# A change to a kernel

A Trainium2 kernel in raw Bass. Each change is traced through the code before it is run; then its result is given, and at the end why.

## The inputs

The reference program's inputs, by name, type and shape:

~~~text
L0_attn_x: float32 [8, 512, 256]
L0_attn_log_A_real: float32 [256, 64]
L0_attn_A_imag: float32 [256, 64]
L0_attn_C_re: float32 [256, 64]
L0_attn_C_im: float32 [256, 64]
L0_attn_log_dt: float32 [256]
L0_attn_D: float32 [256]
L0_attn_ln_w: float32 [256]
L0_attn_ln_b: float32 [256]
L0_ffn_ln_g: float32 [256]
L0_ffn_ln_b: float32 [256]
L0_ffn_rW: float32 [256, 8]
L0_ffn_rb: float32 [8]
L0_ffn_W1: float32 [8, 256, 512]
L0_ffn_b1: float32 [8, 512]
L0_ffn_W2: float32 [8, 512, 256]
L0_ffn_b2: float32 [8, 256]
~~~

## The kernel

This version passes the check below. Parts that the changes do not touch are left out, as marked.

~~~python
import concourse.bass as bass
from concourse import mybir
from concourse.alu_op_type import AluOpType as ALU
F32 = mybir.dt.float32
F32R = mybir.dt.float32r
BF16 = mybir.dt.bfloat16
I32 = mybir.dt.int32
U32 = mybir.dt.uint32
ACT = mybir.ActivationFunctionType
AX = mybir.AxisListType
P = 128
B, T, H, N = 8, 512, 256, 64
E, F = 8, 512
EPS = 1e-5
KT = T // P
QN, PN = 32, 16
SLOTS = QN + 2 * PN
REGION = B * T + P
LAG = 3
TILES = 2 * B * T // P + E - 1
# ... lines 21 to 26 stand in the diff
    def __init__(self, eng, sem):
        self.eng, self.sem, self.n = eng, sem, 0
    def inc(self, ins):
        ins.then_inc(self.sem, 1)
# ... lines 31 to 36 stand in the diff
    def sem(name):
        if name not in sems:
            sems[name] = nc.alloc_semaphore(name)
        return sems[name]
    def at(name, shape, dt, off):
        return nc.alloc_sbuf_tensor_at(name, shape, dt, offset=BASE + off)
# ... lines 43 to 52 stand in the diff
    it = at("it", [P, 2, KT, 2 * P], F32, o0 + 20 * KB)
    yf = [at(f"yf{i}", [P, 2, KT, H], F32, o0 + (28 + 8 * i) * KB) for i in range(2)]
# ... lines 55 to 57 left out
    r = at("r", [P, 4, H], F32, o0 + 54 * KB)
    o = at("o", [P, 4, H], F32, o0 + 58 * KB)
# ... lines 60 to 66 stand in the diff
    sm = at("sm", [P, 8, 2, N], F32, o0 + 62 * KB)
    quant = at("quant", [P, 4, 2, 2, N], F32, o0 + 66 * KB)
# ... lines 69 to 75 stand in the diff
    sc = at("sc", [P, SLOTS], F32, c0 + 1024)
    so = at("so", [P, SLOTS], F32, c0 + 1280)
    dtv = at("dtv", [P, 2, 2], F32, c0 + 1536)
    st = at("st", [P, 4, 4, 6], F32, c0 + 5568)
    mv = [at(f"mv{i}", [P, 4, 2], F32, c0 + 1664 + 32 * i) for i in range(4)]
    sd = at("sd", [P, 4, 4], F32, c0 + 1792)
    eps = at("eps", [P, 2], F32, c0 + 1856)
# ... lines 83 to 89 stand in the diff
    oh = at("oh", [P, 2, 4, E], F32, c0 + 2464)
    mask = at("mask", [P, 4, E], BF16, c0 + 2720)
# ... lines 92 to 94 left out
    posf = at("posf", [P, 4, E], F32, c0 + 2880)
    prod = at("prod", [P, 2, 4, E], F32, c0 + 3008)
# ... lines 97 to 140 stand in the diff
    fw = [[bank(2 * i + c).rearrange("p (k h) -> p k h", k=2) for c in range(2)] for i in range(2)]
    iv = [bank(4 + c) for c in range(2)]
    tp = [bank(6), bank(7)]
# ... lines 144 to 146 left out
    ps_y = [bank(5 + i)[:, 0:H] for i in range(2)]
# ... lines 148 to 155 stand in the diff
    def hn(a):
# ... lines 157 to 160 left out
    def gate(eng):
        eng.sem_inc(sem(f"gate_{eng.engine.name}"), 1)
    class Row:
        def __init__(self, n, k):
            self.b, self.live, self.par = n + k, 0 <= n + k < B, (n + k) % 2
        def first(self, n=1):
            return self.b < n
# ... lines 168 to 175 left out
    def load_expert(eng, e):
        eng.dma_start(w_raw[e][:, 0:1024].rearrange("p (k f) -> p k f", k=2),
# ... lines 178 to 183 stand in the diff
        return isinstance(t, int) and t < n
    with nc.Block() as block:
        @block.sync
        def _(sp):
# ... lines 188 to 191 left out
            sp.dma_start(dtv[:, 0, :], ldt.rearrange("(t p) -> p t", p=P),
                         allow_slow_non_contiguous=True).then_inc(sem("in_modes"), 16)
            sp.dma_start(sc[:, :], slot_scale).then_inc(sem("in_modes"), 16)
# ... lines 195 to 201 stand in the diff
            sp.dma_start(d_rep[:, :], rep(d_skip)).then_inc(sem("in_small"), 16)
            sp.dma_start(lwb[:, 0, :], rep(ln_w)).then_inc(sem("in_small"), 16)
            sp.dma_start(lwb[:, 1, :], rep(ln_b)).then_inc(sem("in_small"), 16)
            sp.dma_start(gb[:, 0, :], ffn_g.rearrange("(t p) -> p t", p=P),
                         allow_slow_non_contiguous=True).then_inc(sem("in_small"), 16)
# ... lines 207 to 213 stand in the diff
                    sp.dma_start(k_dram[j], k_sb[32 * j:32 * j + PN, :]).then_inc(sem(f"k_out{ht}"), 16)
                sp.wait_ge(sem(f"k_out{ht}"), 32)
                for j in (2 * ht, 2 * ht + 1):
# ... lines 217 to 275 stand in the diff
            act.wait_ge(sem("in_modes"), 128)
# ... lines 277 to 279 left out
            nc.scalar.activation(sm[:, 1], quant[:, 1, :, 0, :], ACT.Tanh, scale=0.5).then_inc(sem("k_tanh"), 1)
            act.wait_ge(sem("k_half"), 1)
            nc.scalar.activation(sm[:, 4:6], sm[:, 2:4], ACT.Sin, scale=TURN).then_inc(sem("k_trig"), 1)
            for ht in range(2):
# ... lines 284 to 286 left out
                for g, (lo, hi, src) in enumerate(((QN + PN, SLOTS, QN), (QN, QN + PN, QN), (0, QN, 0))):
                    last = nc.scalar.activation(v[:, lo:hi], v[:, src:src + hi - lo], ACT.Identity,
                                                bias=so[:, lo:lo + 1])
# ... lines 290 to 309 left out
            def split_high(e):
                act.wait_ge(sem(f"in_w{e}"), 32)
                nc.scalar.copy(ws[:, e, 0], w_raw[e][:, :]).then_inc(sem("w_high"), 1)
            def step(n):
# ... lines 314 to 318 left out
                if tail.live:
                    act.wait_ge(sem("zt_mm"), tail.b + 1)
                    if not tail.first():
                        act.wait_ge(sem("lg_mm"), tail.b)
                    for k in range(2):
                        nc.scalar.activation(zt[:, k, :], tp[k], ACT.Identity, bias=gb[:, 1, k:k + 1],
                                             scale=gb[:, 0, k:k + 1]).then_inc(sem("zt_ready"), 1)
                if cur.live:
                    sigma(cur, 1)
                    act.wait_ge(sem("st_o"), cur.b + 1)
                    if not cur.first():
                        act.wait_ge(sem("x1_ready"), cur.b)
                    for k in range(4):
# ... lines 332 to 343 stand in the diff
                    sigma(mid, 3)
                    act.wait_ge(sem("st_x1"), mid.b + 1)
# ... lines 346 to 367 stand in the diff
                    act.wait_ge(sem("tz_mm"), t + 1)
                    if not early(t):
                        act.wait_ge(sem("z_split"), t)
                    for k in range(2):
                        last = nc.scalar.activation(z_f[:, k], ps_z[q][:, k], ACT.Identity, bias=gb[:, 1, k:k + 1],
                                                    scale=gb[:, 0, k:k + 1])
                    last.then_inc(sem("zf_ready"), 1)
                t, q = i, par
                if live(t):
                    act.wait_ge(sem("th_mm"), t + 1)
                    if not early(t, 2):
                        act.wait_ge(sem("l2_mm"), t - 1)
                    nc.scalar.copy(h_hl[q][:, 0], ps_t[q]).then_inc(sem("h_high"), 1)
                t, q = i + 1, 1 - par
                if live(t):
                    act.wait_ge(sem("hb_ready"), t + 1)
                    if not early(t, 2):
# ... lines 385 to 418 stand in the diff
            V = nc.vector
            def do(ins):
                seq.inc(ins)
                seq.wait()
            def stats(src, slot):
                for k in range(4):
                    last = V.bn_stats(st[:, slot, k, :], src(k))
                do(last)
                for k in range(4):
                    last = V.bn_aggr(mv[slot][:, k, :], st[:, slot, k, :])
                last.then_inc(sem(f"var{slot}"), 1)
            V.memset(eps[:, 0:1], EPS)
            V.memset(eps[:, 1:2], EPS * EPS).then_inc(sem("one"), 1)
# ... lines 432 to 492 left out
            for ht in range(2):
# ... lines 494 to 507 left out
                do(V.tensor_tensor(kr[:, G0:G1], kr[:, G0:G1], wide(2), ALU.mult))
# ... lines 509 to 524 stand in the diff
                if not row.first():
                    dve.wait_ge(sem("yf_ready"), 2 * n - 2)
                if not row.first(2):
                    dve.wait_ge(sem("inv_mm"), row.b - 1)
# ... lines 529 to 533 left out
                V.tensor_tensor(tmp[u][:, 1], im, kf[:, 0, ks], ALU.mult).then_inc(sem("mult_done"), 1)
            def inverse(row, slot):
                dve.wait_ge(sem(f"sd{slot}"), row.b + 1)
                return V.reciprocal(rs[:, slot, 0:4], sd[:, slot, :])
            def split_low(e):
# ... lines 539 to 550 stand in the diff
                    last = V.tensor_tensor(oh[:, c], iota8[:, 0].unsqueeze(1).to_broadcast([P, 4, E]),
# ... lines 552 to 554 left out
            def place(row):
                dve.wait_ge(sem("rank_mm"), row.b + 1)
# ... lines 557 to 563 left out
                V.tensor_copy(carry_b[:, :], carry[:, :]).then_inc(sem("carry_ready"), 1)
# ... lines 565 to 571 stand in the diff
                if cur.live:
                    dve.wait_ge(sem("s_copied"), cur.b + 1)
                    c = iv[0].rearrange("p (j h) -> p j h", j=2)
                    V.tensor_tensor(r[:, 0:2], c, s_sb[:, :, :], ALU.add)
                    V.tensor_tensor(r[:, 2:4], c, s_sb[:, :, :], ALU.subtract).then_inc(sem("r_ready"), 1)
# ... lines 577 to 583 stand in the diff
                    do(inverse(cur, 2))
# ... lines 585 to 588 left out
                    dve.wait_ge(sem("o_norm"), cur.b + 1)
# ... lines 590 to 596 left out
                if new.live:
                    do(inverse(new, 0))
# ... lines 599 to 605 stand in the diff
                    do(inverse(cur, 1))
                    V.scalar_tensor_tensor(rs[:, 1, 4:8], mv[1][:, :, 0], -1.0, rs[:, 1, 0:4], ALU.mult,
                                           ALU.mult).then_inc(sem("st_o"), 1)
                if nxt.live:
# ... lines 610 to 616 stand in the diff
                    if not mid.first():
                        dve.wait_ge(sem("zn_ready"), mid.b)
                    do(inverse(mid, 3))
# ... lines 620 to 625 stand in the diff
            steps(step)
# ... lines 627 to 661 stand in the diff
            do(V.reciprocal(rsm[:, 0], rsm[:, 0]))
# ... lines 663 to 672 left out
            for c in range(2):
# ... lines 674 to 683 stand in the diff
                    V.tensor_copy(z_hl[q][:, 0], z_f[:, :, :]).then_inc(sem("z_high"), 1)
# ... lines 685 to 701 left out
                if live(t):
                    e = dve.value_load(tab[0:1, 1, bass.ds(t, 1)], min_val=0, max_val=E - 1)
# ... lines 704 to 723 stand in the diff
                for k in range(4):
                    last = V.bn_aggr(mvm[par][:, k, :], st[:, par, k, :])
                last.then_inc(sem("m_var"), 1)
            def scale(b, par):
                dve.wait_ge(sem("m_sd"), b + 1)
                V.reciprocal(rm[:, par, 1, :], rm[:, par, 0, :]).then_inc(sem("m_inv"), 1)
# ... lines 730 to 751 stand in the diff
# ... lines 752 to 767 left out
                pool.wait_ge(sem("mult_done"), n + 1)
# ... lines 769 to 773 left out
            def step(n):
                new, nxt, cur, tail = (Row(n, k) for k in (2, 1, -1, -LAG))
                if nxt.live:
                    combine(nxt, 0)
                if new.live:
                    pool.wait_ge(sem("xn_ready"), new.b + 1)
                    if not new.first(2):
                        pool.wait_ge(sem("fwd_mm"), 2 * (new.b - 1))
                    G.tensor_tensor(pm[new.par][:, 0], xn[:, 0:2], xn[:, 2:4], ALU.add).then_inc(sem("pm_ready"), 1)
                    G.tensor_tensor(pm[new.par][:, 1], xn[:, 0:2], xn[:, 2:4], ALU.subtract).then_inc(sem("pm_ready"), 1)
                if nxt.live:
# ... lines 785 to 791 stand in the diff
                    for c in range(2):
                        for k in range(4):
                            pool.indirect_dma_start(
# ... lines 795 to 835 stand in the diff
# ... lines 836 to 868 left out
                    pe.wait_ge(sem("mult_done"), n - 1)
# ... lines 870 to 885 left out
                    last.then_inc(sem("inv_mm"), 1)
            def step(n):
                nxt, cur, tail = Row(n, 1), Row(n, 0), Row(n, -LAG)
                if nxt.live:
                    fwd(nxt, 0)
                if tail.live:
                    pe.wait_ge(sem("zn_ready"), tail.b + 1)
                    if not tail.first():
                        pe.wait_ge(sem("pos_ready"), tail.b)
# ... lines 895 to 898 left out
                if nxt.live:
# ... lines 900 to 915 stand in the diff
                    pe.wait_ge(sem("mask_ready"), tail.b + 1)
# ... lines 917 to 970 left out
                    last.then_inc(sem("l2_mm"), 1)
            pe.wait_ge(sem("tab_ready"), 1)
# ... lines 973 to 975 left out
def consts():
# ... lines 977 to 988 left out
    scale = np.broadcast_to(s, (P, SLOTS))
# ... lines 990 to 993 left out
# ... lines 994 to 1000 stand in the diff
# ... lines 1001 to 1014 left out
        args.append(nc.dram_tensor(name, given[name].shape, mybir.dt.from_np(given[name].dtype), kind="ExternalInput").ap())
# ... lines 1016 to 1020 left out
~~~

## The check

Each version is built for the chip and then run in the instruction-level simulator with its race detector on. The run must end, and the outputs must be finite and agree with the reference within bounds. A version can fail by a data race, a semaphore race, a deadlock, NaN or inf, wrong values, a read of memory that it has not written, or a refusal by the build. The simulator fills memory that was never written with NaN and refuses most reads of bytes that still belong to an earlier tile.

## Change 1, to the kernel above

~~~diff
--- before.py
+++ after.py
@@ -21,6 +21,8 @@
 ROWS = E * REGION + E * P
 ROUND = 12582912.0
 TURN = 6.283185
+W = H + 2
+TRASH = 2 * B * T
 KB = 1024
 BASE = 16512
 class Seq:
@@ -31,6 +33,7 @@
         self.n += 1
     def wait(self):
         self.eng.wait_ge(self.sem, self.n)
+TAB = E * E + 2 * (TILES + 1)
 def program(nc, x, fwd_tab, inv_tab, lag_tab, slot_scale, slot_off, ident_in, upper_in, tile_tab, lar, aim, cre, cim,
             ldt, d_skip, ln_w, ln_b, ffn_g, ffn_b, r_w, r_b, w1, b1, w2, b2, out, dbg=None):
     sems = {}
@@ -43,10 +46,10 @@
     v = at("v", [P, SLOTS, P], F32, 0)
     kr = at("kr", [P, SLOTS, P], F32, 32 * KB)
     mag = at("mag", [P, QN + PN, P], F32, 64 * KB)
-    zn = [at(f"zn{i}", [P, 4, H], F32, (80 + 4 * i) * KB) for i in range(2)]
-    xs = at("xs", [P, B, 4, H], F32, 88 * KB)
-    kf = at("kf", [P, 2, KT, H], F32, 120 * KB)
-    o0 = 128 * KB
+    xs = [at(f"xs{b}", [P, 4, H], F32, k * KB) for b, k in enumerate((88, 92, 80, 84, 96, 100, 112, 116))]
+    kf = at("kf", [P, 2, KT, H], F32, 104 * KB)
+    zn = [at(f"zn{i}", [P, 4, W], F32, 120 * KB + 4 * i * 4 * W) for i in range(2)]
+    o0 = 128 * KB + 64
     xn = at("xn", [P, 4, H], F32, o0)
     pm = [at(f"pm{i}", [P, 2, 2, H], F32, o0 + (4 + 4 * i) * KB) for i in range(2)]
     ft = at("ft", [P, 2, 2, T], F32, o0 + 12 * KB)
@@ -60,7 +63,6 @@
     dl = at("dl", [P, 4, H], F32, o0 + 62 * KB)
     zt = at("zt", [P, 2, T], F32, o0 + 66 * KB)
     lwb = at("lwb", [P, 2, H], F32, o0 + 70 * KB)
-    lg = at("lg", [E, T], F32, o0 + 72 * KB)
     k_sb = at("k_sb", [P, 64 * QN], F32, o0 + 44 * KB)
     kh = at("kh", [P, 2, T], F32, o0 + 54 * KB)
     k_t = at("k_t", [P, KT, H], F32, o0 + 58 * KB)
@@ -69,7 +71,7 @@
     sm2 = at("sm2", [P, 14, 2, N], F32, 64 * KB)
     qt = at("qt", [P, 4, H], F32, o0 + 0 * KB)
     raw = at("raw", [P, 4, 2, N], F32, o0 + 4 * KB)
-    c0 = o0 + 74 * KB
+    c0 = o0 + 73 * KB
     ident = at("ident", [P, P], F32, c0)
     upper = at("upper", [P, 2, P], BF16, c0 + 512)
     upper_f = at("upper_f", [P, 2, P], F32, o0 + 58 * KB)
@@ -83,7 +85,7 @@
     rs = at("rs", [P, 4, 8], F32, c0 + 1920)
     gb = at("gb", [P, 2, 2], F32, c0 + 2048)
     rw_sb = at("rw_sb", [P, 2, E], F32, c0 + 2080)
-    rb_sb = at("rb_sb", [E, 8], F32, c0 + 2144)
+    rb_sb = at("rb_sb", [P, E], F32, c0 + 2144)
     mx = at("mx", [P, 4, 8], F32, c0 + 2176)
     mi = at("mi", [P, 4, 8], U32, c0 + 2304)
     mif = at("mif", [P, 2, 4], F32, c0 + 2432)
@@ -97,44 +99,44 @@
     posr = at("posr", [P, 2, 4], F32, c0 + 3264)
     pos = [at(f"pos{i}", [P, 2, 4], U32, c0 + 3296 + 32 * i) for i in range(2)]
     iota8 = at("iota8", [P, 2, E], F32, c0 + 3360)
-    pos_all = at("pos_all", [P, B, 2, 4], F32, c0 + 3424)
+    lgs = at("lgs", [P, 4, E], F32, c0 + 3424)
+    tok = at("tok", [P, B, 4], F32, c0 + 3552)
     stat1 = at("stat1", [P, B, 2, 4], F32, c0 + 3680)
     mx_all = at("mx_all", [P, B, 4, E], F32, c0 + 3936)
     tab = at("tab", [1, 2, TILES + 1], I32, c0 + 4960)
+    d_rep = at("d_rep", [P, H], F32, o0 + 72 * KB)
+    tab_e = at("tab_e", [P, TILES + 1], F32, c0 + 5952)
+    dest = at("dest", [P, TILES + 1], U32, c0 + 6240)
+    dst = [at(f"dst{i}", [P, 1], U32, c0 + 6528 + 32 * i) for i in range(2)]
+    flag = at("flag", [P, 1], F32, c0 + 6592)
     ws = at("ws", [P, E, 2, 2048], F32R, 0)
     w_raw = [at(f"w_raw{e}", [P, 2048], F32, (16 * e + 8) * KB) for e in range(E)]
-    b1r = at("b1r", [P, E, F], F32, o0)
+    x1m = at("x1m", [P, B, 4, H], F32, 112 * KB + 64)
     b2r = at("b2r", [P, E, H], F32, o0 + 16 * KB)
-    z_in = [at(f"z_in{i}", [P, H], F32, o0 + (24 + i) * KB) for i in range(2)]
-    z_f = at("z_f", [P, 2, P], F32, o0 + 26 * KB)
-    z_hl = [at(f"z_hl{i}", [P, 2, 2, P], F32R, o0 + (27 + 2 * i) * KB) for i in range(2)]
-    hb = at("hb", [P, F], F32, o0 + 31 * KB)
-    hg = [at(f"hg{i}", [P, F], F32, o0 + (33 + 2 * i) * KB) for i in range(2)]
-    h_hl = [at(f"h_hl{i}", [P, 2, 4, P], F32R, o0 + (37 + 4 * i) * KB) for i in range(2)]
-    y_sb = [at(f"y_sb{i}", [P, H], F32, o0 + (45 + i) * KB) for i in range(2)]
-    ya = [at(f"ya{i}", [P, 2, 4, H], F32, o0 + 8 * i * KB) for i in range(2)]
-    x1s = [at(f"x1s{i}", [P, 4, H], F32, (4 * i) * KB) for i in range(2)]
-    acc = [at(f"acc{i}", [P, 4, H], F32, (8 + 4 * i) * KB) for i in range(2)]
-    fin = [at(f"fin{i}", [P, 4, H], F32, (16 + 4 * i) * KB) for i in range(2)]
-    m0 = o0 + 47 * KB
+    z_in = [at(f"z_in{i}", [P, W], F32, o0 + 24 * KB + 1056 * i) for i in range(2)]
+    z_f = at("z_f", [P, 2, P], F32, o0 + 27 * KB)
+    z_hl = [at(f"z_hl{i}", [P, 2, 2, P], F32R, o0 + (28 + 2 * i) * KB) for i in range(2)]
+    hb = at("hb", [P, F], F32, o0 + 32 * KB)
+    hg = [at(f"hg{i}", [P, F], F32, o0 + (34 + 2 * i) * KB) for i in range(2)]
+    h_hl = [at(f"h_hl{i}", [P, 2, 4, P], F32R, o0 + (38 + 4 * i) * KB) for i in range(2)]
+    y_sb = [at(f"y_sb{i}", [P, H], F32, o0 + (46 + i) * KB) for i in range(2)]
+    m0 = o0 + 48 * KB
     cnt = at("cnt", [P, 8, E], F32, m0)
     tri = at("tri", [P, E, E], F32, m0 + 256)
-    cmp_t = at("cmp_t", [1, TILES + 1, E], F32, m0 + KB)
-    cmp_n = at("cmp_n", [1, TILES + 1, E], F32, m0 + 4 * KB)
-    tf = at("tf", [1, 6, TILES + 1], F32, m0 + 7 * KB)
-    iot = at("iot", [P, 2, TILES + 1], F32, m0 + 9 * KB)
-    zpad = at("zpad", [P, E, H], F32, m0 + 10 * KB)
-    padf = at("padf", [P, E], F32, m0 + 18 * KB)
-    y_shift = at("y_shift", [P, B * 2 * 4], F32, m0 + 18 * KB + 128)
-    padi = at("padi", [P, E], U32, m0 + 18 * KB + 32)
-    pcol = at("pcol", [P, 1], F32, m0 + 18 * KB + 64)
-    wsm = at("wsm", [P, B, 4, E], F32, m0 + 19 * KB)
-    y_cmp = at("y_cmp", [P, B * 2 * 4, E], F32, o0 + 71 * KB)
-    wgt = at("wgt", [P, 4, B, 4], F32, m0 + 20 * KB)
-    rsm = at("rsm", [P, 4, B, 4], F32, m0 + 21 * KB)
-    rm = at("rm", [P, 2, 4, 4], F32, m0 + 22 * KB)
-    mvm = [at(f"mvm{i}", [P, 4, 2], F32, m0 + 23 * KB + 32 * i) for i in range(2)]
-    d_rep = at("d_rep", [P, H], F32, o0 + 73 * KB)
+    padi = at("padi", [1, E], I32, m0 + 512)
+    rm = at("rm", [P, 2, 4, 4], F32, m0 + 576)
+    mvm = [at(f"mvm{i}", [P, 4, 2], F32, m0 + 704 + 32 * i) for i in range(2)]
+    wsm = at("wsm", [P, B, 4, E], F32, m0 + KB)
+    wgt = at("wgt", [P, 4, B, 4], F32, m0 + 2 * KB)
+    rsm = at("rsm", [P, 4, B, 4], F32, m0 + 2 * KB + 512)
+    zpad = at("zpad", [P, W], F32, m0 + 3 * KB)
+    b1r = at("b1r", [P, E, F], F32, m0 + 9 * KB)
+    cmp_t = at("cmp_t", [P, TILES + 1, E], F32, o0)
+    cmp_n = at("cmp_n", [P, TILES + 1, E], F32, o0 + 3 * KB)
+    tf = at("tf", [P, 3, TILES + 1], F32, o0 + 6 * KB)
+    iot = at("iot", [P, 2, TILES + 1], F32, o0 + 7 * KB)
+    ya = at("ya", [P, B, 2, 4, H], F32, 0)
+    acc = at("acc", [P, B, 4, H], F32, 64 * KB)
     psum = nc.alloc_psum_tensor("psum", [P, 8 * 512], F32)
     def bank(n, w=1):
         return psum[:, 512 * n:512 * (n + w)]
@@ -148,8 +150,8 @@
     def w_at(e, c, at_, n):
         return ws[:, bass.ds(e, 1), c, at_:at_ + n].rearrange("p a n -> p (a n)")
     k_dram = nc.dram_tensor("k_dram", [4, PN, 64 * QN], F32, kind="Internal").ap()
-    z_rows = nc.dram_tensor("z_rows", [ROWS, H], F32, kind="Internal").ap()
-    y_rows = nc.dram_tensor("y_rows", [TILES * P, H], F32, kind="Internal").ap()
+    z_rows = nc.dram_tensor("z_rows", [ROWS, W], F32, kind="Internal").ap()
+    y_rows = nc.dram_tensor("y_rows", [TRASH + P, H], F32, kind="Internal").ap()
     x1_dram = nc.dram_tensor("x1_dram", [P, B, 4, H], F32, kind="Internal").ap()
     def rep(a, parts=P):
         return bass.AP(a.tensor, a.offset, [[0, parts]] + [list(q) for q in a.ap])
@@ -178,6 +180,8 @@
                       w1[e].rearrange("(k p) f -> p k f", p=P)).then_inc(sem(f"in_w{e}"), 16)
         eng.dma_start(w_raw[e][:, 1024:2048].rearrange("p (k f) -> p k f", k=4),
                       w2[e].rearrange("(k p) f -> p k f", p=P)).then_inc(sem(f"in_w{e}"), 16)
+    def back(n):
+        return n * -1 + (B - 1)
     def live(t):
         return not isinstance(t, int) or 0 <= t < TILES
     def early(t, n=1):
@@ -195,7 +199,8 @@
             sp.dma_start(so[:, :], slot_off).then_inc(sem("in_modes"), 16)
             sp.dma_start(ident[:, :], ident_in).then_inc(sem("in_modes"), 16)
             sp.dma_start(upper_f[:, :, :], upper_in).then_inc(sem("in_upper"), 16)
-            sp.dma_start(xs[:, :, :, :], x).then_inc(sem("in_x"), 16)
+            for b in (0, 1, 4, 5, 6, 7):
+                sp.dma_start(xs[b][:, :, :], x[:, b]).then_inc(sem("in_x"), 16)
             sp.dma_start(lag[:, :, :, :], lag_tab).then_inc(sem("in_lag"), 16)
             sp.dma_start(ft[:, :, :, :], fwd_tab).then_inc(sem("in_tab"), 16)
             sp.dma_start(it[:, :, :, :], inv_tab).then_inc(sem("in_tab"), 16)
@@ -207,7 +212,8 @@
             sp.dma_start(gb[:, 1, :], ffn_b.rearrange("(t p) -> p t", p=P),
                          allow_slow_non_contiguous=True).then_inc(sem("in_small"), 16)
             sp.dma_start(rw_sb[:, :, :], r_w.rearrange("(t p) e -> p t e", p=P)).then_inc(sem("in_small"), 16)
-            sp.dma_start(rb_sb[:, 0:1], r_b.rearrange("(e a) -> e a", a=1)).then_inc(sem("in_small"), 16)
+            sp.dma_start(rb_sb[:, :], rep(r_b)).then_inc(sem("in_small"), 16)
+            sp.dma_start(tok[:, :, :], tile_tab[:, TAB:].rearrange("p (b k) -> p b k", b=B)).then_inc(sem("in_small"), 16)
             for ht in range(2):
                 sp.wait_ge(sem("k_evac"), 2 * ht + 2)
                 for j in (2 * ht, 2 * ht + 1):
@@ -217,59 +223,70 @@
                     sp.dma_start(kh[64 * (j % 2):64 * (j % 2) + 64, ht, :].rearrange("h (p q) -> h p q", p=PN),
                                  k_dram[j].rearrange("p (h q) -> h p q", q=QN)).then_inc(sem(f"k_in{ht}"), 16)
             sp.wait_ge(sem("k_mm"), 2)
+            for b in (2, 3):
+                sp.dma_start(xs[b][:, :, :], x[:, b]).then_inc(sem("in_x2"), 16)
             for e in range(5):
                 load_expert(sp, e)
-            for b in range(B):
-                sp.wait_ge(sem("x1_ready"), b + 1)
-                sp.dma_start(x1_dram[:, b], xs[:, b]).then_inc(sem("x1_stored"), 16)
-            sp.wait_ge(sem("x1_stored"), 16 * B)
-            sp.wait_ge(sem("c_done"), 1)
+            def store_x1(lo, hi):
+                for b in range(lo, hi):
+                    sp.wait_ge(sem("x1_ready"), b + 1)
+                    sp.dma_start(x1_dram[:, b], xs[b][:, :, :]).then_inc(sem("x1_stored"), 16)
+                sp.wait_ge(sem("x1_stored"), 16 * hi)
+            store_x1(0, 4)
+            sp.wait_ge(sem("zn_ready"), 4)
+            load_expert(sp, 5)
+            store_x1(4, 6)
+            sp.wait_ge(sem("zn_ready"), 6)
+            sp.wait_ge(sem("mult_done"), 2 * B)
+            load_expert(sp, 6)
+            sp.wait_ge(sem("inv_mm"), B)
+            for e in range(E):
+                sp.dma_start(b2r[:, e], rep(b2[e])).then_inc(sem("in_b"), 16)
+            store_x1(6, 8)
+            sp.wait_ge(sem("zn_ready"), B)
             sp.dma_start(tri[:, :, :], tile_tab[:, 0:E * E].rearrange("p (a b) -> p a b", a=E)).then_inc(sem("in_e"), 16)
-            sp.dma_start(iot[:, :, :], tile_tab[:, E * E:E * E + 2 * (TILES + 1)].rearrange("p (a b) -> p a b", a=2)).then_inc(sem("in_e"), 16)
-            sp.dma_start(pcol[:, :], tile_tab[:, E * E + 2 * (TILES + 1):],
-                         allow_slow_non_contiguous=True).then_inc(sem("in_e"), 16)
+            sp.dma_start(iot[:, :, :], tile_tab[:, E * E:TAB].rearrange("p (a b) -> p a b", a=2)).then_inc(sem("in_e"), 16)
+            sp.wait_ge(sem("lg_mm"), B)
+            for e in range(E):
+                sp.dma_start(b1r[:, e], rep(b1[e])).then_inc(sem("in_b"), 16)
             for par in range(2):
                 sp.wait_ge(sem(f"scattered{par}"), 64 * B)
-            for e in range(5, E):
-                load_expert(sp, e)
+            load_expert(sp, 7)
+            sp.wait_ge(sem("pad_set"), 1)
             for e in range(E):
-                sp.dma_start(b1r[:, e], rep(b1[e])).then_inc(sem("in_b"), 16)
-                sp.dma_start(b2r[:, e], rep(b2[e])).then_inc(sem("in_b"), 16)
-            sp.wait_ge(sem("zpad_set"), 1)
-            sp.dma_start(z_rows[E * REGION:ROWS, :].rearrange("(p e) h -> p e h", p=P), zpad[:, :, :]).then_inc(sem("tail_rows"), 16)
+                row = sp.value_load(padi[0:1, e:e + 1], min_val=0, max_val=ROWS - P)
+                sp.dma_start(z_rows[bass.ds(row, P), :], zpad[:, :]).then_inc(sem("pads"), 16)
+            sp.dma_start(z_rows[E * REGION:ROWS, :].rearrange("(e p) h -> p e h", p=P),
+                         zpad[:, :].unsqueeze(1).to_broadcast([P, E, W])).then_inc(sem("pads"), 16)
             def load_z(t, par):
                 row = sp.value_load(tab[0:1, 0, bass.ds(t, 1)], min_val=0, max_val=ROWS - P)
                 if not (isinstance(t, int) and t < 2):
                     sp.wait_ge(sem("tz_mm"), t - 1)
+                    sp.wait_ge(sem("dest_ready"), t - 1)
                 sp.dma_start(z_in[par][:, :], z_rows[bass.ds(row, P), :]).then_inc(sem(f"z_in{par}"), 16)
             sp.wait_ge(sem("tab_ready"), 1)
-            sp.wait_ge(sem("tail_rows"), 16)
-            sp.wait_ge(sem("pads"), 16 * E)
+            sp.wait_ge(sem("pads"), 16 * E + 16)
             load_z(0, 0)
             load_z(1, 1)
+            sp.dma_start(x1m[:, 4:8], x1_dram[:, 4:8]).then_inc(sem("x1_in"), 16)
             with sp.Fori(0, (TILES - 3) // 2) as j:
                 load_z(j * 2 + 2, 0)
                 load_z(j * 2 + 3, 1)
             load_z(TILES - 1, 0)
-            def move(b, par):
-                if not (isinstance(b, int) and b < 2):
-                    sp.wait_ge(sem("m_out"), b - 1)
-                sp.dma_start(x1s[par][:, :, :], x1_dram[:, bass.ds(b, 1)].rearrange("p a k h -> p (a k) h")).then_inc(sem(f"x1_in{par}"), 16)
-            def store(b, par):
-                sp.wait_ge(sem("m_out"), b + 1)
-                sp.dma_start(out[:, bass.ds(b, 1)].rearrange("p a k h -> p (a k) h"), fin[par][:, :, :]).then_inc(sem(f"stored{par}"), 16)
             sp.wait_ge(sem("l2_mm"), TILES)
-            move(0, 0)
-            move(1, 1)
-            with sp.Fori(0, B // 2 - 1) as j:
-                store(j * 2, 0)
-                move(j * 2 + 2, 0)
-                store(j * 2 + 1, 1)
-                move(j * 2 + 3, 1)
-            store(B - 2, 0)
-            store(B - 1, 1)
-            for par in range(2):
-                sp.wait_ge(sem(f"stored{par}"), 16 * (B // 2))
+            sp.wait_ge(sem("x1_in"), 16)
+            sp.dma_start(x1m[:, 0:4], x1_dram[:, 0:4]).then_inc(sem("x1_in"), 16)
+            sp.wait_ge(sem("y_out0"), 16 * ((TILES + 1) // 2))
+            sp.wait_ge(sem("y_out1"), 16 * (TILES // 2))
+            y_tok = y_rows[0:TRASH, :].rearrange("(c p b k) h -> p b c (k h)", c=2, b=B, k=4)
+            for n in range(B):
+                if n >= 2:
+                    sp.wait_ge(sem(f"y_in{n % 2}"), 16 * (n // 2))
+                sp.dma_start(ya[:, n].rearrange("p c k h -> p c (k h)"), y_tok[:, B - 1 - n]).then_inc(sem(f"y_in{n % 2}"), 16)
+            for n in range(B):
+                sp.wait_ge(sem("m_out"), n + 1)
+                sp.dma_start(out[:, B - 1 - n], acc[:, n]).then_inc(sem("stored"), 16)
+            sp.wait_ge(sem("stored"), 16 * B)
         @block.scalar
         def _(act):
             seq = Seq(act, sem("act_seq"))
@@ -332,12 +349,6 @@
                         last = nc.scalar.activation(dl[:, k], o[:, k], ACT.Identity, bias=rs[:, 1, 4 + k:5 + k],
                                                     scale=rs[:, 1, k:k + 1])
                     last.then_inc(sem("dl_ready"), 1)
-                if tail.live:
-                    act.wait_ge(sem("lg_mm"), tail.b + 1)
-                    if not tail.first():
-                        act.wait_ge(sem("lt_mm"), tail.b)
-                    nc.scalar.activation(lg[:, :], tp[0][0:E, :], ACT.Identity,
-                                         bias=rb_sb[:, 0:1]).then_inc(sem("lg_ready"), 1)
                 if 0 <= n < 5:
                     split_high(n)
                 if mid.live:
@@ -346,22 +357,23 @@
                     if not mid.first(2):
                         act.wait_ge(sem(f"scattered{mid.par}"), 64 * (mid.b - mid.par))
                     for k in range(4):
-                        last = nc.scalar.activation(zn[mid.par][:, k], xs[:, mid.b, k],
+                        last = nc.scalar.activation(zn[mid.par][:, k, 0:H], xs[mid.b][:, k],
                                                     ACT.Identity, bias=rs[:, 3, 4 + k:5 + k], scale=rs[:, 3, k:k + 1])
                     last.then_inc(sem("zn_ready"), 1)
+                if n in (7, 9):
+                    split_high(5 + (n - 7) // 2)
                 if inv.live:
                     act.wait_ge(sem("inv_mm"), inv.b + 1)
                     if not inv.first():
                         act.wait_ge(sem("r_ready"), inv.b)
                     nc.scalar.copy(s_sb[:, :, :], iv[1].rearrange("p (j h) -> p j h", j=2)).then_inc(sem("s_copied"), 1)
-            act.wait_ge(sem("in_small"), 112)
+            act.wait_ge(sem("in_small"), 128)
             steps(step)
-            act.wait_ge(sem("c_done"), 1)
+            act.wait_ge(sem("pad_set"), 1)
             nc.scalar.activation(rsm[:, 0], stat1[:, :, 1, :], ACT.Sqrt, bias=eps[:, 0:1]).then_inc(sem("rsm_sd"), 1)
-            for e in range(5, E):
-                split_high(e)
             act.wait_ge(sem("wsm_sub"), 1)
             nc.scalar.activation(wsm[:, :, :, :], wsm[:, :, :, :], ACT.Exp).then_inc(sem("wsm_exp"), 1)
+            split_high(E - 1)
             def part(i, par):
                 t, q = i + 2, par
                 if live(t):
@@ -385,34 +397,40 @@
                         act.wait_ge(sem("th_mm"), t - 1)
                     nc.scalar.activation(hg[q][:, :], hb[:, :], ACT.Gelu).then_inc(sem("hg_ready"), 1)
             tiles(act, part)
-            def mix(b, par):
-                act.wait_ge(sem(f"x1_in{par}"), (b - par) * 8 + 16)
-                if not early(b, 2):
-                    act.wait_ge(sem("m_fin"), b - 1)
+            def base(n):
+                b = back(n)
                 for k in range(4):
-                    last = nc.scalar.activation(acc[par][:, k], x1s[par][:, k], ACT.Identity,
+                    last = nc.scalar.activation(acc[:, bass.ds(n, 1), k].rearrange("p a h -> p (a h)"),
+                                                x1m[:, bass.ds(b, 1), k].rearrange("p a h -> p (a h)"), ACT.Identity,
                                                 bias=rsm[:, 1, bass.ds(b, 1), k], scale=rsm[:, 0, bass.ds(b, 1), k])
                 last.then_inc(sem("m_base"), 1)
             def close(b, par):
                 act.wait_ge(sem("m_var"), b + 1)
                 nc.scalar.activation(rm[:, par, 0, :], mvm[par][:, :, 1], ACT.Sqrt, bias=eps[:, 0:1]).then_inc(sem("m_sd"), 1)
                 act.wait_ge(sem("m_rs"), b + 1)
-                if not early(b, 2):
-                    act.wait_ge(sem(f"stored{par}"), (b - par) * 8)
                 for k in range(4):
-                    last = nc.scalar.activation(fin[par][:, k], acc[par][:, k], ACT.Identity,
+                    row = acc[:, bass.ds(b, 1), k].rearrange("p a h -> p (a h)")
+                    last = nc.scalar.activation(row, row, ACT.Identity,
                                                 bias=rm[:, par, 2, k:k + 1], scale=rm[:, par, 1, k:k + 1])
                 last.then_inc(sem("m_fin"), 1)
             act.wait_ge(sem("rsm_ready"), 1)
-            mix(0, 0)
-            with act.Fori(0, B // 2 - 1) as j:
-                mix(j * 2 + 1, 1)
+            act.wait_ge(sem("l2_mm"), TILES)
+            act.wait_ge(sem("x1_in"), 16)
+            base(0)
+            base(1)
+            with act.Fori(0, 1) as j:
+                base(j * 2 + 2)
                 close(j * 2, 0)
-                mix(j * 2 + 2, 0)
+                base(j * 2 + 3)
                 close(j * 2 + 1, 1)
-            mix(B - 1, 1)
-            close(B - 2, 0)
-            close(B - 1, 1)
+            act.wait_ge(sem("x1_in"), 32)
+            with act.Fori(1, B // 2 - 1) as j:
+                base(j * 2 + 2)
+                close(j * 2, 0)
+                base(j * 2 + 3)
+                close(j * 2 + 1, 1)
+            close(6, 0)
+            close(7, 1)
         @block.vector
         def _(dve):
             seq = Seq(dve, sem("dve_seq"))
@@ -509,16 +527,15 @@
                 dve.wait_ge(sem("k_g2"), ht + 1)
                 do(V.tensor_tensor(kr[:, G0:G1], kr[:, G0:G1], kr[:, G1:SLOTS], ALU.add))
                 V.tensor_tensor(v[:, G0:G1], kr[:, G0:G1], mag[:, G0:G1], ALU.mult).then_inc(sem("k_factors"), 1)
-            dve.wait_ge(sem("in_small"), 112)
+            dve.wait_ge(sem("in_small"), 128)
             do(V.tensor_scalar(d_rep[:, :], d_rep[:, :], 1.0, None, ALU.add))
             dve.wait_ge(sem("kf_mm"), 1)
             for k in range(KT):
                 last = V.tensor_tensor(kf[:, 0, k], bank(2, 2)[:, k * H:(k + 1) * H], d_rep[:, :], ALU.add)
             last.then_inc(sem("kf_ready"), 1)
             dve.wait_ge(sem("kf_ready"), 2)
-            dve.wait_ge(sem("in_x"), 16)
-            def xrow(b, k):
-                return xs[:, b, k] if isinstance(b, int) else xs[:, bass.ds(b, 1), k].rearrange("p a h -> p (a h)")
+            dve.wait_ge(sem("in_x"), 96)
+            dve.wait_ge(sem("in_x2"), 32)
             def mult(row, u):
                 n, par = row.b * 2 + u, row.par
                 dve.wait_ge(sem("fwd_mm"), n + 1)
@@ -539,12 +556,14 @@
                 dve.wait_ge(sem("w_high"), e + 1)
                 V.tensor_tensor(ws[:, e, 1], w_raw[e][:, :], ws[:, e, 0].bitcast(F32), ALU.subtract).then_inc(sem("w_low"), 1)
             def choose(row):
-                dve.wait_ge(sem("lt_mm"), row.b + 1)
+                dve.wait_ge(sem("lg_mm"), row.b + 1)
+                do(V.tensor_tensor(lgs[:, :, :], tp[1][:, 0:32].rearrange("p (k e) -> p k e", k=4),
+                                   rb_sb[:, :].unsqueeze(1).to_broadcast([P, 4, E]), ALU.add))
                 for k in range(4):
-                    last = V.max(mx_all[:, row.b, k], tp[1][:, k * E:(k + 1) * E])
+                    last = V.max(mx_all[:, row.b, k], lgs[:, k])
                 do(last)
                 for k in range(4):
-                    last = V.max_index(mi[:, k], mx_all[:, row.b, k], tp[1][:, k * E:(k + 1) * E])
+                    last = V.max_index(mi[:, k], mx_all[:, row.b, k], lgs[:, k])
                 do(last)
                 do(V.tensor_copy(mif[:, :, :], mi[:, :, 0:2].rearrange("p t c -> p c t")))
                 for c in range(2):
@@ -565,7 +584,8 @@
                 do(V.tensor_reduce(posr[:, :, :], prod[:, :, :, :], AX.X, ALU.add))
                 if not row.first(2):
                     dve.wait_ge(sem(f"scattered{row.par}"), 64 * (row.b - row.par))
-                V.tensor_copy(pos_all[:, row.b], posr[:, :, :])
+                V.tensor_copy(zn[row.par][:, :, H], tok[:, row.b])
+                V.tensor_copy(zn[row.par][:, :, H + 1], mif[:, 1])
                 V.tensor_copy(pos[row.par][:, :, :], posr[:, :, :]).then_inc(sem("pos_ready"), 1)
             def step(n):
                 new, nxt, cur, mid, tail = (Row(n, k) for k in (2, 1, -1, -2, -LAG))
@@ -577,7 +597,7 @@
                     dve.wait_ge(sem("r_ready"), cur.b + 1)
                     stats(lambda k: r[:, k], 2)
                 if new.live:
-                    stats(lambda k: xs[:, new.b, k], 0)
+                    stats(lambda k: xs[new.b][:, k], 0)
                 if nxt.live:
                     mult(nxt, 0)
                 if cur.live:
@@ -599,7 +619,7 @@
                     if not new.first():
                         dve.wait_ge(sem("pm_ready"), 2 * new.b)
                     for k in range(4):
-                        last = V.tensor_scalar(xn[:, k], xs[:, new.b, k], mv[0][:, k, 0:1], rs[:, 0, k:k + 1],
+                        last = V.tensor_scalar(xn[:, k], xs[new.b][:, k], mv[0][:, k, 0:1], rs[:, 0, k:k + 1],
                                                ALU.subtract, ALU.mult)
                     last.then_inc(sem("xn_ready"), 1)
                 if cur.live:
@@ -610,7 +630,7 @@
                     mult(nxt, 1)
                 if mid.live:
                     dve.wait_ge(sem("x1_ready"), mid.b + 1)
-                    stats(lambda k: xs[:, mid.b, k], 3)
+                    stats(lambda k: xs[mid.b][:, k], 3)
                 if 0 <= n < 5:
                     split_low(n)
                 if mid.live:
@@ -620,6 +640,8 @@
                     V.tensor_copy(stat1[:, mid.b], mv[3][:, :, :].rearrange("p k c -> p c k"))
                     V.scalar_tensor_tensor(rs[:, 3, 4:8], mv[3][:, :, 0], -1.0, rs[:, 3, 0:4], ALU.mult,
                                            ALU.mult).then_inc(sem("st_x1"), 1)
+                if n in (7, 9):
+                    split_low(5 + (n - 7) // 2)
                 if tail.live:
                     choose(tail)
                     place(tail)
@@ -627,35 +649,26 @@
             dve.wait_ge(sem("zn_ready"), B)
             dve.wait_ge(sem("cnt_mm"), 1)
             do(V.tensor_copy(cnt[:, 0], tp[1][:, 0:E]))
+            V.memset(zpad[:, 0:H], 0.0)
+            V.memset(zpad[:, H + 1:W], -1.0)
+            V.tensor_scalar(zpad[:, H:H + 1], tok[:, 0, 0:1], 1.0 / (4 * B), float(TRASH), ALU.mult, ALU.add)
             V.tensor_scalar(cnt[:, 1], cnt[:, 0], 1.0 / P, (P - 1) / (2.0 * P), ALU.mult, ALU.add)
-            V.memset(zpad[:, :, :], 0.0).then_inc(sem("c_done"), 1)
-            dve.wait_ge(sem("c_done"), 1)
-            dve.wait_ge(sem("in_e"), 48)
+            V.tensor_tensor(padi[:, :], cnt[0:1, 0], iota8[0:1, 1], ALU.add).then_inc(sem("pad_set"), 1)
+            dve.wait_ge(sem("pad_set"), 1)
             do(V.tensor_scalar(cnt[:, 1], cnt[:, 1], ROUND, ROUND, ALU.add, ALU.subtract))
-            do(V.tensor_tensor(padf[:, :], cnt[:, 0], iota8[:, 1], ALU.add))
-            V.tensor_scalar(padi[:, :], padf[:, :], pcol[:, 0:1], None, ALU.add).then_inc(sem("zpad_set"), 1)
+            dve.wait_ge(sem("in_e"), 32)
             do(V.tensor_tensor(tri[:, :, :], tri[:, :, :], cnt[:, 1].unsqueeze(1).to_broadcast([P, E, E]), ALU.mult))
             do(V.tensor_reduce(cnt[:, 2], tri[:, :, :], AX.X, ALU.add))
             NT = TILES + 1
-            do(V.tensor_tensor(cmp_t[:, :, :], cnt[0:1, 2].unsqueeze(1).to_broadcast([1, NT, E]),
-                               iot[0:1, 0].unsqueeze(2).to_broadcast([1, NT, E]), ALU.is_le))
-            do(V.tensor_tensor(cmp_n[:, :, :], cmp_t[:, :, :], cnt[0:1, 1].unsqueeze(1).to_broadcast([1, NT, E]), ALU.mult))
+            do(V.tensor_tensor(cmp_t[:, :, :], cnt[:, 2].unsqueeze(1).to_broadcast([P, NT, E]),
+                               iot[:, 0].unsqueeze(2).to_broadcast([P, NT, E]), ALU.is_le))
+            do(V.tensor_tensor(cmp_n[:, :, :], cmp_t[:, :, :], cnt[:, 1].unsqueeze(1).to_broadcast([P, NT, E]), ALU.mult))
             V.tensor_reduce(tf[:, 0], cmp_t[:, :, :], AX.X, ALU.add)
             do(V.tensor_reduce(tf[:, 1], cmp_n[:, :, :], AX.X, ALU.add))
-            V.tensor_scalar(tab[:, 1], tf[:, 0], float(E - 1), None, ALU.min)
-            do(V.scalar_tensor_tensor(tf[:, 2], tf[:, 0], float(REGION), iot[0:1, 1], ALU.mult, ALU.add))
-            V.scalar_tensor_tensor(tab[:, 0], tf[:, 1], -float(P), tf[:, 2], ALU.mult, ALU.add).then_inc(sem("tab_ready"), 1)
-            for e in range(5, E):
-                split_low(e)
-            V.memset(cnt[:, 3, 0:1], 0.0)
-            V.tensor_scalar(cnt[:, 3, 1:E], cnt[:, 1, 0:E - 1], float(P), float(-REGION), ALU.mult, ALU.add)
-            every = pos_all[:, :, :, :].rearrange("p b c k -> p (b c k)")
-            do(V.tensor_tensor(y_cmp[:, :, :], every.unsqueeze(2).to_broadcast([P, 64, E]),
-                               iota8[:, 1].unsqueeze(1).to_broadcast([P, 64, E]), ALU.is_ge))
-            do(V.tensor_tensor(y_cmp[:, :, :], y_cmp[:, :, :], cnt[:, 3].unsqueeze(1).to_broadcast([P, 64, E]),
-                               ALU.mult))
-            do(V.tensor_reduce(y_shift[:, :], y_cmp[:, :, :], AX.X, ALU.add))
-            do(V.tensor_tensor(every, every, y_shift[:, :], ALU.add))
+            V.tensor_scalar(tab[:, 1], tf[0:1, 0], float(E - 1), None, ALU.min)
+            V.tensor_scalar(tab_e[:, :], tf[:, 0], float(E - 1), None, ALU.min)
+            do(V.scalar_tensor_tensor(tf[:, 2], tf[:, 0], float(REGION), iot[:, 1], ALU.mult, ALU.add))
+            V.scalar_tensor_tensor(tab[:, 0], tf[0:1, 1], -float(P), tf[0:1, 2], ALU.mult, ALU.add).then_inc(sem("tab_ready"), 1)
             V.tensor_tensor(wsm[:, :, :, :], mx_all[:, :, :, :], mx_all[:, :, :, 0:1].to_broadcast([P, B, 4, E]),
                             ALU.subtract).then_inc(sem("wsm_sub"), 1)
             dve.wait_ge(sem("rsm_sd"), 1)
@@ -674,10 +687,17 @@
                 last = V.tensor_tensor(wgt[:, c], wgt[:, c], wgt[:, 3], ALU.mult)
             last.then_inc(sem("rsm_ready"), 1)
             dve.wait_ge(sem("rsm_ready"), 1)
+            split_low(E - 1)
             dve.wait_ge(sem("in_b"), 32 * E)
             def part(i, par):
                 t, q = i + 2, par
                 if live(t):
+                    dve.wait_ge(sem(f"z_in{q}"), (t - q) * 8 + 16)
+                    V.tensor_scalar(flag[:, :], z_in[q][:, H + 1:W], tab_e[:, bass.ds(t, 1)], float(B * T),
+                                    ALU.is_equal, ALU.mult).then_inc(sem("flag_set"), 1)
+                    dve.wait_ge(sem("flag_set"), t + 1)
+                    V.tensor_tensor(dest[:, bass.ds(t, 1)], z_in[q][:, H:H + 1], flag[:, :],
+                                    ALU.add).then_inc(sem("dest_ready"), 1)
                     dve.wait_ge(sem("zf_ready"), t + 1)
                     if not early(t, 2):
                         dve.wait_ge(sem("l1_mm"), t - 1)
@@ -704,20 +724,23 @@
                     dve.wait_ge(sem("l2_mm"), t + 1)
                     if not early(t, 2):
                         dve.wait_ge(sem(f"y_out{q}"), (t - q) * 8)
+                    V.tensor_copy(dst[q][:, :], dest[:, bass.ds(t, 1)])
                     V.tensor_tensor(y_sb[q][:, :], ps_y[q], b2r[:, bass.ds(e, 1)].rearrange("p a f -> p (a f)"),
                                     ALU.add).then_inc(sem("y_ready"), 1)
             tiles(dve, part)
             def mix(b, par):
-                dve.wait_ge(sem(f"gathered{par}"), (b - par) * 64 + 128)
+                dve.wait_ge(sem(f"y_in{par}"), b * 8 + 16 - 8 * par)
                 dve.wait_ge(sem("m_base"), b + 1)
                 for c in range(2):
                     for k in range(4):
-                        last = V.scalar_tensor_tensor(acc[par][:, k], ya[par][:, c, k], wgt[:, c, bass.ds(b, 1), k],
-                                                      acc[par][:, k], ALU.mult, ALU.add)
+                        row = acc[:, bass.ds(b, 1), k].rearrange("p a h -> p (a h)")
+                        last = V.scalar_tensor_tensor(row, ya[:, bass.ds(b, 1), c, k].rearrange("p a h -> p (a h)"),
+                                                      wgt[:, c, bass.ds(back(b), 1), k], row, ALU.mult, ALU.add)
                     last.then_inc(sem("m_mixed"), 1)
                     dve.wait_ge(sem("m_mixed"), b * 2 + c + 1)
+                gate(dve)
                 for k in range(4):
-                    last = V.bn_stats(st[:, par, k, :], acc[par][:, k])
+                    last = V.bn_stats(st[:, par, k, :], acc[:, bass.ds(b, 1), k].rearrange("p a h -> p (a h)"))
                 last.then_inc(sem("m_stat"), 1)
                 dve.wait_ge(sem("m_stat"), b + 1)
                 gate(dve)
@@ -730,22 +753,15 @@
                 dve.wait_ge(sem("m_inv"), b + 1)
                 V.scalar_tensor_tensor(rm[:, par, 2, :], mvm[par][:, :, 0], -1.0, rm[:, par, 1, :], ALU.mult,
                                        ALU.mult).then_inc(sem("m_rs"), 1)
-            def add(b, par):
-                dve.wait_ge(sem("m_fin"), b + 1)
-                V.tensor_tensor(fin[par][:, :, :], fin[par][:, :, :], x1s[par][:, :, :], ALU.add).then_inc(sem("m_out"), 1)
             mix(0, 0)
-            scale(0, 0)
             with dve.Fori(0, B // 2 - 1) as j:
                 mix(j * 2 + 1, 1)
-                add(j * 2, 0)
+                scale(j * 2, 0)
+                mix(j * 2 + 2, 0)
                 scale(j * 2 + 1, 1)
-                mix(j * 2 + 2, 0)
-                add(j * 2 + 1, 1)
-                scale(j * 2 + 2, 0)
             mix(B - 1, 1)
-            add(B - 2, 0)
+            scale(B - 2, 0)
             scale(B - 1, 1)
-            add(B - 1, 1)
         @block.gpsimd
         def _(pool):
             G = nc.gpsimd
@@ -785,7 +801,7 @@
                     combine(nxt, 1)
                 if cur.live:
                     pool.wait_ge(sem("dl_ready"), cur.b + 1)
-                    G.tensor_tensor(xs[:, cur.b], xs[:, cur.b], dl[:, :, :], ALU.add).then_inc(sem("x1_ready"), 1)
+                    G.tensor_tensor(xs[cur.b][:, :, :], xs[cur.b][:, :, :], dl[:, :, :], ALU.add).then_inc(sem("x1_ready"), 1)
                 if tail.live:
                     pool.wait_ge(sem("pos_ready"), tail.b + 1)
                     pool.wait_ge(sem("zn_ready"), tail.b + 1)
@@ -795,41 +811,20 @@
                                 z_rows, bass.IndirectOffsetOnAxis(ap=pos[tail.par][:, c, k:k + 1], axis=0),
                                 zn[tail.par][:, k], None).then_inc(sem(f"scattered{tail.par}"), 16)
             steps(step)
-            for par in range(2):
-                pool.wait_ge(sem(f"scattered{par}"), 64 * B)
-            pool.wait_ge(sem("zpad_set"), 1)
-            for e in range(E):
-                pool.indirect_dma_start(z_rows, bass.IndirectOffsetOnAxis(ap=padi[:, e:e + 1], axis=0),
-                                        zpad[:, e], None).then_inc(sem("pads"), 16)
-            pool.wait_ge(sem("tab_ready"), 1)
-            def store(t, q):
+            def scatter_y(t, q):
                 pool.wait_ge(sem("y_ready"), t + 1)
-                pool.dma_start(y_rows[bass.ds(t * P, P), :], y_sb[q][:, :]).then_inc(sem(f"y_out{q}"), 16)
+                gate(pool)
+                pool.indirect_dma_start(y_rows, bass.IndirectOffsetOnAxis(ap=dst[q][:, 0:1], axis=0),
+                                        y_sb[q][:, :], None).then_inc(sem(f"y_out{q}"), 16)
             with pool.Fori(0, (TILES - 1) // 2) as j:
-                store(j * 2, 0)
-                store(j * 2 + 1, 1)
-            store(TILES - 1, 0)
-            pool.wait_ge(sem("rsm_ready"), 1)
-            pool.wait_ge(sem("y_out0"), 16 * ((TILES + 1) // 2))
-            pool.wait_ge(sem("y_out1"), 16 * (TILES // 2))
-            def gather(b, par):
-                if not early(b, 2):
-                    pool.wait_ge(sem(f"gathered{par}"), (b - par) * 64)
-                G.tensor_copy(pos[par][:, :, :], pos_all[:, bass.ds(b, 1)].rearrange("p a c k -> p (a c) k")).then_inc(sem("m_pos"), 1)
-                pool.wait_ge(sem("m_pos"), b + 1)
-                if not early(b, 2):
-                    pool.wait_ge(sem("m_var"), b - 1)
-                gate(pool)
-                for c in range(2):
-                    for k in range(4):
-                        pool.indirect_dma_start(ya[par][:, c, k], None, y_rows,
-                                                bass.IndirectOffsetOnAxis(ap=pos[par][:, c, k:k + 1], axis=0)
-                                                ).then_inc(sem(f"gathered{par}"), 16)
-            gather(0, 0)
-            gather(1, 1)
-            with pool.Fori(0, B // 2 - 1) as j:
-                gather(j * 2 + 2, 0)
-                gather(j * 2 + 3, 1)
+                scatter_y(j * 2, 0)
+                scatter_y(j * 2 + 1, 1)
+            scatter_y(TILES - 1, 0)
+            pool.wait_ge(sem("x1_in"), 32)
+            with pool.Fori(0, B) as n:
+                pool.wait_ge(sem("m_fin"), n + 1)
+                row = acc[:, bass.ds(n, 1)]
+                G.tensor_tensor(row, row, x1m[:, bass.ds(back(n), 1)], ALU.add).then_inc(sem("m_out"), 1)
         @block.tensor
         def _(pe):
             TE = nc.tensor
@@ -900,16 +895,13 @@
                     fwd(nxt, 1)
                 if tail.live:
                     pe.wait_ge(sem("zt_ready"), 2 * tail.b + 2)
-                    for k in range(2):
-                        last = TE.matmul(tp[0][0:E, :], rw_sb[:, k, :], zt[:, k, :], start=k == 0, stop=k == 1)
+                    for q in range(4):
+                        for k in range(2):
+                            last = TE.matmul(tp[1][:, q * E:(q + 1) * E], zt[:, k, q * P:(q + 1) * P], rw_sb[:, k, :],
+                                             start=k == 0, stop=k == 1)
                     last.then_inc(sem("lg_mm"), 1)
                 if cur.live:
                     inverse(cur, 0)
-                if tail.live:
-                    pe.wait_ge(sem("lg_ready"), tail.b + 1)
-                    for q in range(4):
-                        last = TE.transpose(tp[1][:, q * E:(q + 1) * E], lg[:, q * P:(q + 1) * P], ident[0:E, 0:E])
-                    last.then_inc(sem("lt_mm"), 1)
                 if cur.live:
                     inverse(cur, 1)
                 if tail.live:
@@ -994,7 +986,7 @@
     up = np.stack([np.triu(np.ones((P, P)), 1), np.ones((P, P))], 1)
     nt = TILES + 1
     tile = np.concatenate([np.tile(np.concatenate([np.tril(np.ones((E, E))).ravel(), np.arange(nt), P * np.arange(nt)]),
-                                   (P, 1)), np.arange(P)[:, None]], 1)
+                                   (P, 1)), np.arange(P * B * 4).reshape(P, B * 4)], 1)
     return [np.ascontiguousarray(a, dtype=np.float32) for a in (fwd, inv, lag, scale, off, np.eye(P), up, tile)]
 _INS = ["log_A_real", "A_imag", "C_re", "C_im", "log_dt", "D", "ln_w", "ln_b"]
 _FFN = ["ln_g", "ln_b", "rW", "rb", "W1", "b1", "W2", "b2"]
~~~

### Trace

1. The hunks, in order.
 - Constants: W = 258, TRASH = 8192, TAB = 64 + 2(TILES+1), with TILES = 64+7 = 71.
 - SBUF: xs becomes eight tiles, kf moves to 104 KB, zn widens to W at 120 KB, o0 gains 64 bytes, lg goes, and c0 is o0+73 KB. New: lgs, tok, tab_e, dest, dst, flag, x1m, one large ya and one large acc.
 - DRAM: z_rows has W columns; y_rows has TRASH+P rows in token order.
 - sync: x loads are split over in_x and in_x2, experts 5 to 7 load earlier, pads are direct writes, and the tail becomes y_in loads.
 - scalar: the lg copy goes; splits 5 and 6 move into steps 7 and 9; `base` and `close` replace `mix` and `close`.
 - vector: choose adds rb_sb into lgs; place writes token and expert columns; flag and dest come per tile.
 - gpsimd: y is scattered and the residual added. tensor: logits go straight into tp[1].

2. Space at the top. BASE is 16512 and o0 is 128 KB+64 = 131136. c0 = o0+73 KB = 205888, and flag ends at c0+6596 = 212484. Adding BASE gives 228996, against 224 KiB = 229376. It fits by 380 bytes. d_rep at o0+72 KB ends at o0+73 KB = c0. lwb spans o0+70 to 72 KB. No overlap.

3. Constant-area offsets. lgs at 3424 needs 128 and ends at 3552; tok needs 8·4·4 = 128 and ends at 3680, where stat1 starts. tab is 2·72·4 = 576 from 4960, ending at 5536 before st at 5568. st is 4·4·6·4 = 384, ending at 5952. tab_e takes 288 to 6240, dest 288 to 6528, dst0 6528, dst1 6560, flag 6592. rb_sb is 32 bytes at 2144, ending at mx, 2176. All are disjoint.

4. xs positions: b0 88, b1 92, b2 80, b3 84, b4 96, b5 100, b6 112, b7 116; kf is 104 to 112; zn is 120 KB plus 8256, ending at 131136 = o0. mag is 48·512 = 24 KB, 64 to 88, so it covers xs[2] and xs[3] (80 to 88). Those load after `sp.wait_ge(sem("k_mm"), 2)`. Does that follow the last use of mag? mag is read into v for k_factors, which the kernel matmuls consume; k_mm at 2 follows both halves. The passing version loaded experts into ws at 0 onwards behind the same wait, which covers v, kr and mag alike.

5. Expert slots: expert e occupies 16e to 16e+16 KB, raw in the upper 8. Expert 5 raw is 88 to 96: xs[0], xs[1]. Its load follows x1_stored for 0 to 3 and zn_ready 4, whose ACT reads are rows 0 to 3. Stats of those rows precede zn. ws[5] begins at 80: xs[2], xs[3], written by split_high(5) at n=7. Row 3's zn comes at n=5 and stores are complete before in_w5. Expert 6 is 96 to 112: xs[4], xs[5] and kf. raw 6 is 104 to 112, loaded after zn_ready 6 and mult_done 16. mult_done is incremented on the last of mult's operations; is the earlier kf read covered? DVE is in order, and the gpsimd combine reads tmp, not kf. split_high(6) at n=9 needs in_w6, which needs mult_done 16: nxt row 7 at n=6, earlier. It needs x1_stored 4 to 5: n=6. No cycle. Expert 7 is 112 to 128 with xs[6], xs[7] and zn: raw 120 to 128, loaded after both scattered sems and zn_ready 8; the zn read is covered. The split writes 112 to 120 after in_w7, and store_x1(6,8) precedes that. zn ends at 128 KB+64, unaffected.

6. x1m starts at 112 KB+64 with 32 KB, that is to 144 KB+64 = o0+16 KB. Rows 4 to 7 land at 128 KB+64 = o0 to o0+16 KB. This covers cmp_t, cmp_n, tf, iot, last read by the DVE before tab_ready; sync waits on tab_ready before issuing. The write of tab[:,0] is the increment and the do() calls precede. `tab_e` is written before a do, so it is covered. Rows 0 to 3 at 112+64 to o0 cover ws[7]: after l2_mm 71. x1_in is 16 first, then a further 16 after a wait for 16. Sound.

7. b2r at o0+16 KB loads after inv_mm 8. The span is o0+16 to o0+24: ft at 12 KB is [2,2,512] = 8 KB, 12 to 20; it at 20 to 28. ft's readers are the forward matmuls, complete before mult_done 16. it's readers finish by inv_mm 8. b1r at m0+9 KB = o0+57 to 73 KB covers r, o, dl, zt, lwb and d_rep. It waits for lg_mm 8 and zn_ready 8. zt's last reader is lg_mm. d_rep was read early. lwb, dl and o: readers precede x1_ready 8. s_sb is in left-out lines. m0 = o0+48 holds cnt, tri, with tri loaded after zn_ready 8; yf1 spans o0+36 to 44 and the 44 to 54 KB area is partly unseen. The old tri lay at o0+47.25 KB behind a c_done wait, which came later. mult_done 16 and inv_mm 8 are now passed, so tmp-like buffers are done.

8. Is iot's target xn and pm? iot at o0+7 KB, 576 bytes, lies in pm0 (4 to 8). Forward matmuls are done. zpad at m0+3 KB = o0+51 is written by DVE after zn_ready 8.

9. choose: tp[1] receives the eight matmul groups in disjoint columns. Each group finishes before the next starts, so `first_mm` clearing earlier bits harms nothing. tp[1] also holds the transpose for zt k=1; does writing lg over it wait for its ACT read? `zt_ready` 2b+2 covers that. Rank matmuls in the left-out lines use some bank after mask_ready, downstream of DVE's reads. The next zt transposes into tp[1] wait on zn_ready and pos_ready of tail.b, following lgs. Two DVE operands: one PSUM, one SBUF. Legal. In mid-row, ACT's wait `lg_mm` ≥ tail.b still guards zt.

10. place writes `zn[row.par][:, :, H]` and H+1 before pos_ready. zn_ready writes only 0:H. A slot reuse waits on scattered 64(b−par): for b=2, 128 = 8·16 for row 0. Row 7 parity 1 totals 4·128 = 512 = 64·8. mif[:,1] as second operand: mif is [P,2,4] with index c, so mif[:,1] is the expert of choice 1. A token appears in one expert region as choice 0 or 1; flag = (column == tile expert)·4096, so choice 1 goes to 4096 + token. Correct. Same-engine mif was written under do().

11. tok is p·32 + b·4 + k, in [0,4096). y_tok is "(c p b k)": row c·4096+p·32+b·4+k. They agree. Pads: H column = tok[:,0,0]/32 + 8192 = p + 8192, expert −1 so flag is 0; dest 8192+p lies within TRASH+P. The 1/32 factor is exact.

12. Pads written at padi = cnt + iota8[1] (the e·REGION base by its earlier use), rows count to count+127. The last row in a tile is covered. Tiles past the last expert: tf[:,0] is clipped to 7 in tab[:,1] and tab_e only, and its row goes beyond; the old code had the tail rows at E·REGION for that. tile t of total count T: tf0 = 8 → 8·REGION + 128t − 128·total. With at most 71 tiles and at least 64, up to 7 unused tiles reach rows E·REGION to +896, within the E·P tail. REGION is 4224, so a region pad fits. Their expert −1 gives trash. Both DMA sets are waited with 16·9 and wait scattered before writing pads. The tail DMA's source broadcasts.

13. zpad is written without an intermediate wait before pad_set, in order on the DVE, and pad_set increments on the last instruction, padi. Does completion of a later DVE operation imply the earlier writes? The queue is strict FIFO and the passing code relies on the same form at `last.then_inc`. padi reads cnt[0:1,0] after do. ACT's pad_set wait only guards stat1.

14. Tile loop. load_z waits tz_mm t−1 and dest_ready t−1, covering PE and DVE reads of z_in. The flag for tile t+1 overwrites flag after dest for t has read it: the DVE's wait for z_high at t+1 lies between. dest is read at dst copy after l2_mm. For t, z_in wait (t−q)·8+16: t=2 gives 32. The prologue with i=−2 runs through `tiles`, so t=0 is covered. `tab_e[:, bass.ds(t,1)]` as a pointer scalar with register offset: wgt uses the same form. DVE dest write → dst read: dest_ready is not waited by DVE, but many waits and operations, ending in l2_mm, lie between, and l2_mm is downstream of z_high, later in DVE order. dst overwrite waits y_out (t−q)·8.

15. scatter_y: y_ready on the y_sb add, after dst. y_out counts are 36 and 35 transfers of 16. Two in-flight tiles write disjoint rows except trash. Trash rows 8192+p receive writes from several padded tiles, from concurrent indirect DMAs, with no wait between them: tile t and t+1 can both hold trash, for example the unused tail tiles or two one-tile experts. Is the DRAM write-write overlap ordered? scatter_y(t+1) waits y_ready t+2 only, not y_out of t. y_sb reuse orders t+2 after t, but t+1 against t stays open. The contents are never read, since y_tok stops at TRASH. A detector that goes by address could report it, though for an indirect DMA the destination rows are data-dependent; the earlier z_rows scatters likewise lie unordered over one tensor, but with disjoint rows. Whether indirect targets are tracked per row is not shown.

16. Tail. ya spans 0 to 64 KB (8·2·4·1 KB) and acc 64 to 96 KB: both over ws, after l2_mm 71. ya loads follow y_out, which follow y_ready after l2_mm. base reads x1m rows 7 to 4 (back(0)=7) after x1_in 16; after four bases, waits 32 for rows 3 to 0. The first Fori trip j=0 does base 2,3; trips j=1,2 do base 4 to 7. y_in: b=2 needs 32, b=3 needs 3·8+16−8 = 32. Right. sync's y_in wait for n=2 is 16·1: sound.

17. m_base precedes mix, and the DVE order mix(1), scale(0), mix(2), scale(1) against ACT base(2), close(0), base(3), close(1): mix(2) needs m_base 3, given before close(0). m_var(1) comes from mix(1). rm by parity: close(b) Sqrt writes rm[par,0], whose reader b−2 is past by m_rs in ACT's own order. mvm[par] rewritten by mix(b+2): mix(2) follows scale(0), which waited m_sd 1. gpsimd adds after m_fin, out after m_out. `st` par slot reuse follows the DVE's own waits on m_mixed.

18. The riskiest access is the shared trash rows of step 15; nothing printed orders neighbouring tiles there, but the values are dead. All else closes with a line, the moved slots by the store and zn_ready waits. The forecast leans to a pass, with a reported DRAM write-write race as the main alternative.

Verdict before the run: it passes the check (chance of passing: 66 in 100).

### Result

The version failed with a data race.

~~~text
RaceCondition: Single-core race (core 0)
WRITE(y_rows) without proper synchronization with prior op WRITE(y_rows) that updates y_out0 to 544, but this WRITE only waited on y_out0 >= 528. Both are SDMA packets (numbered per (queue, engine) ring, over the whole run, in the order their producers registered them): prior is packet #130 on SWDGE queue 0 (qPoolDynamic) engine 15; current is packet #131 on SWDGE queue 0 (qPoolDynamic) engine 0: different SDMA engines of one queue, and nothing but a waited semaphore orders packets across engines. Remedy: wait the earlier DMA's semaphore before issuing the later one, or keep every packet of on [cut]
Prior Instruction I-3538 :  PL DMACopy out=[dt.float32@y_rows_set:[[256, 8320], [1, 256]]] in=[dt.float32@y_sb0_150_set:[[256, 128], [1, 256]], dt.uint32@dst0_126_set:[[1, 128], [1, 1]], R[Pool_last_index_3536]] queue=qPoolDynamic mode=Copy oob_is_err=True cce_op=AluOpType.bypass single_packet=False ant_dge_precooked=False  update:S[y_out0]+=16
Current Instruction I-3545 :  PL DMACopy out=[dt.float32@y_rows_set:[[256, 8320], [1, 256]]] in=[dt.float32@y_sb1_151_set:[[256, 128], [1, 256]], dt.uint32@dst1_127_set:[[1, 128], [1, 1]], R[Pool_last_index_3543]] queue=qPoolDynamic mode=Copy oob_is_err=True cce_op=AluOpType.bypass single_packet=False ant_dge_precooked=False  update:S[y_out1]+=16
~~~

## Trying a fix

Step 15 found it. The prior write's y_out0 544 = 34·16 completes tile 66; the current write, tile 67 from y_sb1 through dst1, had only 528, tile 64. Both reach shared trash rows, on engines 15 and 0. `scatter_y` must wait for the preceding tile's scatter.

~~~diff
--- before.py
+++ after.py
@@ -814,4 +814,5 @@
             def scatter_y(t, q):
                 pool.wait_ge(sem("y_ready"), t + 1)
+                pool.wait_ge(sem(f"y_out{1 - q}"), t * 8 + 8 * q)
                 gate(pool)
                 pool.indirect_dma_start(y_rows, bass.IndirectOffsetOnAxis(ap=dst[q][:, 0:1], axis=0),
~~~

Tile 67 now waits for y_out0 544, and an even tile t for y_out1 8t: exactly the preceding tile's full count. Tile 0 waits for zero and tile 70 for 560. Counted scatters are issued earlier on the same queue, so no cycle arises, and later increments follow the wait. No space changes. The main risk is a tail fault that this race hid; the printed tail counts and buffer reuses close. Chance of passing: 85 in 100.

The patched version passed the check.

The run confirms that the wait removes the reported race and that the loop still ends with right values; it was not run on a chip. It orders the writes themselves, so the fault is cured. The cause's "Both reach shared trash rows" is inferred from the code, since the message prints no rows. Neighbouring scatters can no longer overlap, even where both tiles hold only real tokens. Separate trash rows per parity might keep that overlap; this is untried.

## Why change 1 failed

The rule is on the DMA page of the Trainium skill: nothing orders packets across engines but a waited completion semaphore. Before the change `y_rows[bass.ds(t * P, P), :]` gave each tile its own rows.

On a chip the order is equally open. If the overlap is only trash, no output changes, since `y_tok` reads `y_rows[0:TRASH, :]` (not run).

The trace in hindsight. Step 15 reached the pair: "scatter_y(t+1) waits y_ready t+2 only, not y_out of t". It then noted that the contents are never read, and left it at "Whether indirect targets are tracked per row is not shown". Step 18 let "the values are dead" outweigh the open order.

The printed check says otherwise: a version fails by a data race, and it names no exemption for bytes that are never read. The comparison with the `z_rows` scatters did not help, because those rows are disjoint, as the step itself says. Its first example, the unused tail tiles, would have sufficed: with 71 tiles run and as few as 64 needed, two neighbouring unused tiles both write rows 8192 to 8319.

Step 9 miscounts: its "eight matmul groups" are four groups of two matmuls each, since the loop runs `q in range(4)` and starts a group at `k == 0`; its conclusion about `first_mm` is not affected. Step 7's "tmp-like buffers are done" rests partly on unprinted allocations and was not a full closure.

To carry over. When DMAs that can be in flight together may write the same rows, such as padded tiles scattered into a shared dump region, check that each later one is issued only once its issuing engine is ordered after the completion of the earlier ones that may write those rows, as here by a wait for their full completion count. Rows that nobody reads still count as a data race for this check.
